# A change to a kernel

A Trainium2 kernel in Tile for eight cores. Each change is traced through the code before it is run; then its result is given, and at the end why.

## The inputs

From the reference program:

~~~python
kernel_name = 'mk_perceiver_d1_seqx_r4_7905e2'
~~~

The reference program's inputs, by name, type and shape, before any split over the cores:

~~~text
x: bfloat16 [2, 256, 256]
ctx_1024: bfloat16 [2, 4096, 256]
L0_xattn_Wq: bfloat16 [256, 256]
L0_xattn_bq: bfloat16 [256]
L0_xattn_Wk: bfloat16 [256, 256]
L0_xattn_bk: bfloat16 [256]
L0_xattn_Wv: bfloat16 [256, 256]
L0_xattn_bv: bfloat16 [256]
L0_xattn_Wo: bfloat16 [256, 256]
L0_xattn_bo: bfloat16 [256]
L0_attn_W_kv: bfloat16 [256, 64]
L0_attn_g_kv: bfloat16 [64]
L0_attn_W_kdec: bfloat16 [64, 256]
L0_attn_W_vdec: bfloat16 [64, 256]
L0_attn_W_q: bfloat16 [256, 128]
L0_attn_W_qdec: bfloat16 [128, 256]
L0_attn_W_krope: bfloat16 [256, 512]
L0_attn_W_qrope: bfloat16 [128, 512]
L0_attn_W_o: bfloat16 [256, 256]
L0_ffn_router_W: bfloat16 [256, 8]
L0_ffn_router_b: bfloat16 [8]
L0_ffn_W1: bfloat16 [8, 256, 1024]
L0_ffn_b1: bfloat16 [8, 1024]
L0_ffn_W2: bfloat16 [8, 1024, 256]
L0_ffn_b2: bfloat16 [8, 256]
~~~

## The kernel

This version passes the check below. Parts that the changes do not touch are left out, as marked.

~~~python
import numpy as np
import concourse.bass as bass
from concourse import mybir
I32 = mybir.dt.int32
F32 = mybir.dt.float32
BF = mybir.dt.bfloat16
AF = mybir.ActivationFunctionType
OP = mybir.AluOpType
AX = mybir.AxisListType
G8 = [list(range(8))]
def input_shard_spec():
    return {
# ... lines 13 to 15 left out
def bc(ap, dim, n):
    shp = list(ap.shape)
    shp[dim] = n
    return ap.broadcast_to(shp)
def _tables():
# ... lines 21 to 25 left out
    for j in range(4):
# ... lines 27 to 29 left out
        for kt in range(2):
            k = kt * 128 + np.arange(128)[:, None]
            q = j * 64 + np.arange(64)[None, :]
            t[j, :, 2 + kt, :] = (k <= q)
    return t
LIMIT = 75.0
def kernel(tc, ins, outs):
    from contextlib import ExitStack
    with ExitStack() as es:
        _body(tc, ins, outs[0], es)
def _body(tc, ins, out, es):
# ... lines 41 to 44 left out
    pool = es.enter_context(tc.sbuf_pool(name="sb", bufs=1))
    loop = es.enter_context(ExitStack())
    pp = loop.enter_context(tc.sbuf_pool(name="pp", bufs=8))
    pro = ExitStack()
    psP = pro.enter_context(tc.psum_pool(name="psP", bufs=1))
    auxpool = [psP]
    PE, ACT, DVE = mybir.EngineType.PE, mybir.EngineType.Activation, mybir.EngineType.DVE
    def sb(shape, dt, name):
        return pool.tile(shape, dt, name=name)
    def aux(shape, dt):
        return auxpool[0].tile(shape, dt, name="aux", tag="aux")
    vcopy = nc.vector.tensor_copy
    acopy = nc.scalar.copy
# ... lines 58 to 69 left out
    def ctxld(a, n):
        nc.sync.dma_start(ctx_sb[:, a:a + n, :],
                          ctx_d[0, bass.ds(j_s * 1024 + 128 * a, 128 * n), :].rearrange("(t p) c -> p t c", p=128))
    braw = sb([128, 6], BF, "braw")
    def bld(n, k):
        with nc.allow_non_contiguous_dma(reason="bias columns"):
# ... lines 76 to 85 left out
    nc.sync.dma_start(bvb[:], bc(W("xattn_bv")[:].rearrange("(a c) -> a c", a=1), 0, 128))
    pid = nc.partition_id()
    b4 = (pid // 4) * 4
    ident = sb([128, 128], BF, "ident")
    nc.gpsimd.memset(ident[:], 0.0)
    nc.gpsimd.affine_select(out=ident[:], in_=ident[:], compare_op=OP.not_equal, fill=1.0, base=0,
# ... lines 92 to 95 left out
    w1 = sb([128, 8, 2, 1024], BF, "w1")
# ... lines 97 to 100 left out
    tab_t = sb([128, 4, 64], F32, "tab_t")
    def w1ld(e):
        nc.sync.dma_start(w1[:, e], W("ffn_W1")[e].rearrange("(k p) f -> p k f", p=128))
    small = [lambda: nc.sync.dma_start(x_own[:], x_d[0, bass.ds(j_s * 64, 64), :]),
             lambda: nc.sync.dma_start(tab_t[:], tab[bass.ds(j_s, 1)].rearrange("a p k t -> (a p) k t"))]
    def wload(name, k, n, part=128):
        t = sb([part, k, n], BF, "w_" + name)
        small.append(lambda: nc.sync.dma_start(t[:], W("attn_" + name)[:, :].rearrange("(k p) n -> p k n", p=part)))
        return t
    def rowload(name, n, parts):
        t = sb([parts, n], BF, "r_" + name)
        small.append(lambda: nc.sync.dma_start(t[:], bc(W(name)[:].rearrange("(a c) -> a c", a=1), 0, parts)))
        return t
    w_krope = wload("W_krope", 2, 512)
    w_qrope = wload("W_qrope", 1, 512)
    w_kv = wload("W_kv", 2, 64)
    w_q = wload("W_q", 2, 128)
    w_qdec = wload("W_qdec", 1, 256)
    w_o = wload("W_o", 2, 256)
    w_kdec = wload("W_kdec", 1, 256, 64)[:, 0, :]
    w_vdec = wload("W_vdec", 1, 256, 64)[:, 0, :]
# ... lines 122 to 125 left out
    small.append(lambda: nc.sync.dma_start(rw[:], W("ffn_router_W")[:, :].rearrange("(k p) n -> p k n", p=128)))
    b1 = sb([8, 1024], BF, "b1")
    small.append(lambda: nc.sync.dma_start(b1[:], W("ffn_b1")[:, :]))
    b2 = sb([8, 256], BF, "b2")
    small.append(lambda: nc.sync.dma_start(b2[:], W("ffn_b2")[:, :]))
    big = [lambda e=e: w1ld(e) for e in range(8)] + [lambda e=e: w2ld(e) for e in range(3)]
    while big or small:
        for _ in range(2):
            if small:
                small.pop(0)()
        if big:
            big.pop(0)()
    def ln(dst, src, st, mv, lnv, rs):
        nc.vector.bn_stats(st, src)
        nc.vector.bn_aggr(mv, st)
        nc.scalar.activation(lnv, mv[:, 1:2], AF.Ln, bias=epsT[:mv.shape[0], 0:1])
        nc.scalar.activation(rs, lnv, AF.Exp, scale=-0.5)
        nc.vector.tensor_scalar(dst, src, mv[:, 0:1], rs, OP.subtract, OP.mult)
    def tr4(ps, raw):
        for o in range(2):
            for i in range(2):
                nc.tensor.transpose(ps[:, i, o * 128:(o + 1) * 128], raw[:, o, i * 128:(i + 1) * 128], ident[:])
    wkT = sb([128, 2, 256], BF, "wkT")
    wqT = sb([128, 2, 256], BF, "wqT")
    xh = sb([128, 2, 256], BF, "xh")
    st0 = sb([128, 2, 6], F32, "st0")
    mv0 = sb([128, 2, 2], F32, "mv0")
    lv0 = sb([128, 2], F32, "lv0")
    rs0 = sb([128, 2], F32, "rs0")
    xhT = sb([128, 2, 256], BF, "xhT")
    ctxT = sb([128, 2, 1024], BF, "ctxT")
    KT = sb([128, 2, 1024], BF, "KT")
    Vx = sb([128, 8, 16, 32], BF, "Vx")
    nc.gpsimd.memset(Vx[:, :, :, 16:32], 0.0)
    nc.gpsimd.memset(Vx[:, :, :, 16:17], 1.0)
    Qbd = sb([128, 2, 2, 256], BF, "Qbd")
    hmask = sb([128, 2], F32, "hmask")
    bcol = sb([128, 8], F32, "bcol")
    zt = sb([128, 512], BF, "zt")
    manual = ExitStack()
    manual.enter_context(tc.manual_schedule(engines={PE, ACT, DVE}))
    bnk = lambda n, dt: psP.tile([128, 2, 256], dt, name=n, tag=n)
    wkp, wqp, xhp, cxp = [bnk(n, BF) for n in ("wkp", "wqp", "xhp", "cxp")]
    warm = psP.tile([128, 512], F32, name="warm", tag="warm")
# ... lines 170 to 179 stand in the diff
        nc.vector.bn_aggr(mv0[:, t, :], st0[:, t, :])
    tr4(wkp, wraw["Wk"])
    tr4(wqp, wraw["Wq"])
    nc.scalar.activation(lv0[:], mv0[:, :, 1], AF.Ln, bias=epsT[:, 0:1])
    nc.scalar.activation(rs0[:], lv0[:], AF.Exp, scale=-0.5)
    for t in range(2):
        nc.vector.tensor_scalar(xh[:, t, :], x_sb[:, t, :], mv0[:, t, 0:1], rs0[:, t:t + 1], OP.subtract, OP.mult)
    vcopy(wkT[:], wkp[:])
    tr4(cxp, ctx_sb[:, 0:2, :])
    warmup(2, 256)
    acopy(wqT[:], wqp[:])
    acopy(ctxT[:, :, 0:256], cxp[:])
    tr4(xhp, xh)
    warmup(2, 256)
    nc.vector.tensor_reduce(hmask[:], ident[:].rearrange("p (g h f) -> p h g f", h=2, f=16), AX.XY, OP.add)
    nc.vector.tensor_copy(bcol[:, 0:4], braw[:, 0:4])
    for hf in range(2):
        nc.vector.tensor_tensor(bcol[:, 4 + 2 * hf:6 + 2 * hf], bc(bcol[:, hf:hf + 1], 1, 2), hmask[:], OP.mult)
    vcopy(xhT[:], xhp[:])
    def do_ctxT(a, n):
        ps = aux([128, 2, n * 128], BF)
        for c in range(2):
            for t in range(n):
                nc.tensor.transpose(ps[:, c, t * 128:(t + 1) * 128], ctx_sb[:, a + t, c * 128:(c + 1) * 128], ident[:])
        vcopy(ctxT[:, :, a * 128:(a + n) * 128], ps[:])
    def do_KT(hf, a, n, ps=None, act=False):
        if ps is None:
            ps = aux([128, n * 128], F32)[:]
        sl = slice(a * 128, (a + n) * 128)
        for c in range(2):
            nc.tensor.matmul(ps, wkT[:, c, hf * 128:(hf + 1) * 128], ctxT[:, c, sl], start=(c == 0), stop=(c == 1))
        if act:
            nc.scalar.activation(KT[:, hf, sl], ps, AF.Identity, bias=bcol[:, 2 + hf:3 + hf])
        else:
            nc.vector.tensor_scalar(KT[:, hf, sl], ps, bcol[:, 2 + hf:3 + hf], None, OP.add)
    def do_Q(hf, ps=None):
        if ps is None:
            ps = [aux([128, 256], F32)]
        edges = [0, 256] if len(ps) == 1 else [0, 176, 256]
        for k in range(len(ps)):
            sl = slice(edges[k], edges[k + 1])
# ... lines 221 to 223 left out
            if k == 0:
                nc.vector.scalar_tensor_tensor(Qbd[:, hf, :, sl], bc(ps[k][:, 0:w].unsqueeze(1), 1, 2), bcol[:, hf:hf + 1],
                                               bc(hmask[:].unsqueeze(2), 2, w), OP.add, OP.mult)
            else:
                for hh in range(2):
                    nc.scalar.activation(Qbd[:, hf, hh, sl], ps[k][:, 0:w], AF.Identity, bias=bcol[:, 4 + 2 * hf + hh:5 + 2 * hf + hh], scale=hmask[:, hh:hh + 1])
    do_KT(0, 0, 2, ktp[:], act=True)
    do_Q(0, [qp[0], qp[1]])
    warmup(5, 256)
    cmask = sb([128, 8], BF, "cmask")
    rmask = sb([128, 4], BF, "rmask")
    sel = sb([128, 128], BF, "sel")
    nc.vector.tensor_reduce(cmask[:], ident[:].rearrange("p (g f) -> p g f", f=16), AX.X, OP.max)
    nc.vector.tensor_reduce(rmask[:], ident[:].rearrange("p (g f) -> p g f", f=32), AX.X, OP.max)
    nc.vector.tensor_copy(sel[:].rearrange("p (c m) -> p c m", m=32), bc(ident[:, 16:128:32].unsqueeze(2), 2, 32))
    manual.close()
    pro.close()
    psS = loop.enter_context(tc.psum_pool(name="psS", bufs=2))
    psA = loop.enter_context(tc.psum_pool(name="psA", bufs=1))
    psX = loop.enter_context(tc.psum_pool(name="psX", bufs=3))
# ... lines 244 to 246 left out
    woT = sb([128, 4, 256], BF, "woT")
    nc.gpsimd.memset(wop[:, :, :, 16:32], 0.0)
    nc.gpsimd.tensor_copy(wop[:, :, :, 0:16], wraw["Wo"][:].rearrange("p o (h d) -> p o h d", d=16))
    def do_woT():
        for half in range(2):
            ps = aux([128, 2, 256], BF)
            for g in range(2):
                for o in range(2):
                    G = half * 2 + g
                    nc.tensor.transpose(ps[:, g, o * 128:(o + 1) * 128], wop[:, o, 4 * G:4 * G + 4, :].rearrange("p h d -> p (h d)"), ident[:])
            vcopy(woT[:, 2 * half:2 * half + 2, :], ps[:])
    def do_wT(dst, n):
        ps = aux([128, 2, 256], BF)
        tr4(ps, wraw[n])
        vcopy(dst[:], ps[:])
    def vevac(dst, ps):
        hd = lambda a: a.rearrange("p (h d) -> p h d", d=16)
        nc.vector.tensor_tensor(dst, hd(ps[:]), hd(bvb[:]), OP.add)
    def do_V(kt):
        ps = aux([128, 256], F32)
        for c in range(2):
            nc.tensor.matmul(ps[:], ctxT[:, c, kt * 128:(kt + 1) * 128], wvT[:, c, :], start=(c == 0), stop=(c == 1))
        vevac(Vx[:, kt, :, 0:16], ps)
    sends = [sb([128, 8, 129], BF, "send0"), sb([128, 8, 128], BF, "send1")]
    recvs = [sb([128, 16, 129], BF, "recv0"), sb([128, 16, 128], BF, "recv1")]
    for t_ in sends:
        nc.gpsimd.memset(t_[:], 0.0)
    accs = {}
    banks = [(hf, kt, g) for hf in range(2) for kt in range(8) for g in range(4)]
    trip = [banks[i:i + 2] for i in range(0, 64, 2)]
    def scores(t):
        n = len(trip[t])
        s = psS.tile([128, 2, 512], F32, name="S", tag="S")
        for i, (hf, kt, g) in enumerate(trip[t]):
            nc.tensor.matmul(s[:, i, :], KT[32 * g:32 * g + 32, hf, kt * 128:(kt + 1) * 128],
                             Qbd[32 * g:32 * g + 32, hf, :, :], start=True, stop=True)
        p = pp.tile([128, 2, 512], BF, name="P", tag="P")
        nc.scalar.activation(p[:, 0:n, :].rearrange("p a b -> p (a b)"), s[:, 0:n, :].rearrange("p a b -> p (a b)"), AF.Exp, scale=0.25)
        return p
    def evac(hf):
        a = accs[hf]
        o = sends[hf][:, bass.ds(b4, 4), 0:128].rearrange("p j (g t) -> p g j t", g=2)
        (vcopy if hf == 0 else acopy)(o, a[:].rearrange("p g (j t) -> p g j t", j=4))
    def av(t, p):
        hf, kt, g = trip[t][0]
        gp = g // 2
        if kt == 0 and gp == 0:
            accs[hf] = psA.tile([128, 2, 256], F32, name="acc", tag="acc")
        for c in range(4):
            nc.tensor.matmul(accs[hf][32 * c:32 * c + 32, gp, :], Vx[:, kt, hf * 8 + gp * 4 + c, :],
                             p[:, c // 2, (c % 2) * 256:(c % 2) * 256 + 256],
                             start=(kt == 0 and gp == 0), stop=(kt == 7), skip_group_check=True)
        if kt == 7 and gp == 1:
            evac(hf)
            exchange(hf)
    def exchange(hf):
        r = recvs[hf][:, 0:8, :]
        with tc.collective(replica_groups=G8, shared_outs=[r], sems=1) as cc:
            n = cc.remote_dma_broadcast_einops(r, sends[hf][:], remote_sem=cc.sems[0], rearrange="R p S f -> S p R f")
            cc.wait_inc(cc.sems[0], n, acquire=[r])
    kmax = sb([128, 2], F32, "kmax")
    kb = sb([128, 2, 8], BF, "kb")
    absQ = sb([128, 2, 2, 256], BF, "absQ")
    bnd = sb([128, 1], BF, "bnd")
    def bound1(hf):
        nc.vector.scalar_tensor_tensor(absQ[:, hf], Qbd[:, hf], -1.0, Qbd[:, hf], OP.mult, OP.max)
        nc.vector.tensor_reduce(kmax[:, hf:hf + 1], KT[:, hf, :], AX.X, OP.max, apply_absolute_value=True)
        nc.vector.tensor_scalar(kb[:, hf, :], cmask[:], kmax[:, hf:hf + 1], None, OP.mult)
    def bound2():
        ps = aux([128, 2, 2, 8], F32)
        for qt in range(2):
            for hf in range(2):
# ... lines 319 to 325 stand in the diff
        1: [lambda: do_KT(0, 2, 2), lambda: do_wT(wvT, "Wv")],
        2: [lambda: do_V(0)],
        3: [lambda: do_KT(0, 4, 4)],
        4: [A(0), A(1)],
        5: [lambda: do_V(1), lambda: do_V(2)],
        6: [A(2), A(3), A(4), A(5)],
        7: [lambda: do_V(3), lambda: do_V(4)],
        8: [A(6), A(7)],
        9: [lambda: do_KT(1, 0, 4), lambda: bound1(0)],
        10: [A(8), A(9)],
        11: [lambda: do_KT(1, 4, 4)],
        12: [lambda: do_V(5), lambda: do_Q(1)],
        13: [lambda: do_V(6), lambda: bound1(1)],
# ... lines 339 to 352 stand in the diff
    rd = sb([128, 2, 128], F32, "rd")
    OT = sb([128, 2, 128], BF, "OT")
    x1 = sb([64, 256], F32, "x1")
    xb = sb([64, 256], F32, "xb")
    ones = sb([128, 128], BF, "ones")
    nc.gpsimd.memset(ones[:], 1.0)
    flag = sb([1, 2], I32, "flag")
    okc = sb([128, 2], BF, "okc")
    bmx = sb([128, 2], F32, "bmx")
    def combine(hf, off, act):
        ps = aux([128, 128], F32)
        for r in range(4):
            nc.tensor.matmul(ps[:], sel[:], recvs[hf][:, bass.ds(off + r, 1), 0:128].rearrange("p r f -> p (r f)"), start=(r == 0), stop=(r == 3))
        nc.vector.tensor_reduce(sm[:, hf, :], recvs[hf][:, bass.ds(off, 4), 0:128].rearrange("p r f -> p f r"), AX.X, OP.add)
        if act:
            nc.scalar.activation(rd[:, hf, :], ps[:], AF.Ln)
            nc.scalar.activation(rd[:, hf, :], rd[:, hf, :], AF.Exp, scale=-1.0)
# ... lines 370 to 377 stand in the diff
    def ldflag(i, val):
        return nc.values_load(flag[0:1, i:i + 1], min_val=0, max_val=val)
    def late_loads():
# ... lines 381 to 391 stand in the diff
            for f in plan[t]:
                f()
# ... lines 394 to 399 stand in the diff
        for kk in range(k):
            dv = d[:, kk, :].rearrange("p (h t f) -> p h t f", t=2, f=16)
# ... lines 402 to 409 stand in the diff
    nc.gpsimd.tensor_copy(identf[:], ident[:])
    iota8 = sb([64, 8], F32, "iota8")
    nc.gpsimd.iota(iota8[:], pattern=[[1, 8]], base=0, channel_multiplier=0, allow_small_or_imprecise_dtypes=True)
    nc.gpsimd.tensor_add(xb[:], x_own[:], bob[:])
    def negm(dst, mx, fb):
        nm = fb.tile([64, 16], F32, name="nm", tag="nm")
        nc.vector.tensor_scalar(nm[:], mx[:], -1.0, None, OP.mult)
        nc.vector.tensor_tensor(dst[:], bc(nm[:].unsqueeze(2), 2, 64), bc(ident[0:64, 0:64].unsqueeze(1), 1, 16), OP.mult)
    def cross_fallback(fb):
        Qo = fb.tile([128, 2, 2, 64], BF, name="Qo")
        vcopy(Qo[:], Qbd[:, :, :, bass.ds((pid % 4) * 64, 64)])
        mxq = fb.tile([64, 16], F32, name="mxq")
        nc.vector.memset(mxq[:], -1e30)
        nmx = fb.tile([64, 16, 64], BF, name="nmx")
        osum = fb.tile([128, 4, 64], F32, name="osum")
        nc.vector.memset(osum[:], 0.0)
        cch = fb.tile([128, 4, 256], BF, name="cch")
        cTf = fb.tile([128, 2, 512], BF, name="cTf")
        KTf = fb.tile([128, 2, 512], BF, name="KTf")
        Vf = fb.tile([128, 4, 16, 32], BF, name="Vf")
        mxc = fb.tile([64, 16], F32, name="mxc")
        nc.gpsimd.memset(Vf[:], 0.0)
        nc.gpsimd.memset(Vf[:, :, :, 16:17], 1.0)
        def chunk(c):
            nc.sync.dma_start(cch[:], ctx_d[0, bass.ds(c * 512, 512), :].rearrange("(t p) c -> p t c", p=128))
            ps = aux([128, 2, 512], BF)
            for d in range(2):
                for t in range(4):
                    nc.tensor.transpose(ps[:, d, t * 128:(t + 1) * 128], cch[:, t, d * 128:(d + 1) * 128], ident[:])
            vcopy(cTf[:], ps[:])
            for hf in range(2):
                ps = aux([128, 512], F32)
                for d in range(2):
                    nc.tensor.matmul(ps[:], wkT[:, d, hf * 128:(hf + 1) * 128], cTf[:, d, :], start=(d == 0), stop=(d == 1))
                nc.vector.tensor_scalar(KTf[:, hf, :], ps[:], bcol[:, 2 + hf:3 + hf], None, OP.add)
        with tc.For_i(0, 8) as c:
            chunk(c)
            for h in range(16):
                hf, g, hh = h // 8, (h % 8) // 2, h % 2
                ps = aux([64, 512], F32)
                nc.tensor.matmul(ps[:], Qo[32 * g:32 * g + 32, hf, hh, :], KTf[32 * g:32 * g + 32, hf, :], start=True, stop=True)
                nc.vector.tensor_reduce(mxc[:, h:h + 1], ps[:], AX.X, OP.max)
            nc.vector.tensor_tensor(mxq[:], mxq[:], mxc[:], OP.max)
        negm(nmx, mxq, fb)
        with tc.For_i(0, 8) as c:
            chunk(c)
            for t in range(4):
                ps = aux([128, 256], F32)
                for d in range(2):
                    nc.tensor.matmul(ps[:], cTf[:, d, t * 128:(t + 1) * 128], wvT[:, d, :], start=(d == 0), stop=(d == 1))
                vevac(Vf[:, t, :, 0:16], ps)
            a = psA.tile([128, 4, 64], F32, name="acc", tag="acc")
            for kt in range(4):
                for hf in range(2):
                    s = aux([128, 512], F32)
                    nc.tensor.matmul(s[:], ones[0:64, :], nmx[:, hf * 8:hf * 8 + 8, :].rearrange("p h t -> p (h t)"), start=True, stop=False, skip_group_check=True)
                    for g in range(4):
                        nc.tensor.matmul(s[:, g * 128:(g + 1) * 128], KTf[32 * g:32 * g + 32, hf, kt * 128:(kt + 1) * 128],
                                         Qo[32 * g:32 * g + 32, hf, :, :], start=False, stop=True, skip_group_check=True)
                    p = pp.tile([128, 8, 64], BF, name="Pf", tag="P")
                    nc.scalar.activation(p[:].rearrange("p h t -> p (h t)"), s[:], AF.Exp, scale=0.25)
                    for h in range(8):
                        c4, G = h % 4, hf * 2 + h // 4
                        nc.tensor.matmul(a[32 * c4:32 * c4 + 32, G, :], Vf[:, kt, hf * 8 + h, :], p[:, h, :],
                                         start=(kt == 0 and G == 0), stop=(kt == 3), skip_group_check=True)
            nc.vector.tensor_tensor(osum[:], osum[:], a[:], OP.add)
        for hf in range(2):
            for s0 in (8, 12):
                nc.vector.memset(recvs[hf][:, s0:s0 + 4, :], 0.0)
                vcopy(recvs[hf][:, s0, 0:128], osum[:, hf * 2:hf * 2 + 2, :].rearrange("p g t -> p (g t)"))
        combine(0, 8, False)
    with tc.sbuf_pool(name="fb", bufs=1) as fb:
# ... lines 482 to 535 stand in the diff
        n = cc.remote_dma_broadcast_einops(krA[:], kr[:].rearrange("p m t -> p (m t)"), remote_sem=cc.sems[0], repeat="R p f -> S p R f")
# ... lines 537 to 685 stand in the diff
    nc.vector.tensor_tensor(lg[:], ps[:], rb[:], OP.add)
    mx8 = sb([64, 8], F32, "mx8")
    nc.vector.max(mx8[:], lg[:])
    ix8 = sb([64, 8], mybir.dt.uint32, "ix8")
    nc.vector.max_index(ix8[:], mx8[:], lg[:])
    ixf = sb([64, 1], F32, "ixf")
# ... lines 692 to 740 stand in the diff
    nc.vector.scalar_tensor_tensor(y[:], ps[:], gate[:, 0:1], x2[:], OP.mult, OP.add)
    yA = sb([64, 8, 256], BF, "yA")
    with tc.collective(replica_groups=G8, shared_outs=[yA[:]], sems=1) as cc:
        n = cc.remote_dma_broadcast_einops(yA[:], y[:], remote_sem=cc.sems[0], repeat="R p f -> S p R f")
        cc.wait_inc(cc.sems[0], n, acquire=[yA[:]])
    nc.sync.dma_start(out[:, :, :].rearrange("b (j p) c -> p (b j) c", p=64), yA[:])
~~~

## The check

Each version is built for the chip and then run in the instruction-level simulator with its race detector on. The run must end, and the outputs must be finite and agree with the reference within bounds. A version can fail by a data race, a semaphore race, a deadlock, NaN or inf, wrong values, a read of memory that it has not written, or a refusal by the build. The simulator fills memory that was never written with NaN and refuses most reads of bytes that still belong to an earlier tile. Tile gives a tile its slot at its first write; tiles of one tag take their slots in the order in which the code first writes them, while other ready work may be reordered; a deadlock over slots is found when the kernel is built. The race detector takes semaphore waits and drains, with what follows from them, as order. Queue order serves between TensorE's matmuls and transposes, except in the row-tile case below; on another engine it does not order a compute instruction's write after an earlier compute instruction's read, whatever the distance. It also counts as data races, when nothing orders them, two engines on one PSUM bank and 32-partition quadrant, reads included; two matmuls from different row tiles of one tiling mode into one bank and quadrant; and two Pool instructions in which different Q7 cores both read or both write the same 16 partitions, the cores being counted from each operand's start partition. A wait on an engine's compute instruction covers its earlier compute instructions. Most reads of SBUF or PSUM bytes last written under another tensor's name are refused, padding included.

## Change 1, to the kernel above

~~~diff
--- before.py
+++ after.py
@@ -170,10 +170,10 @@
     ktp = psP.tile([128, 256], F32, name="ktp", tag="ktp")
     qp = [psP.tile([128, 256], F32, name="qp%d" % k, tag="qp%d" % k) for k in range(2)]
     nc.vector.memset(zt[:], 0.0)
-    def warmup(k, n=512):
+    def warmup(k, n, dst=None):
         for _ in range(k):
-            nc.tensor.matmul(warm[:, 0:n], zt[:, 0:128], zt[:, 0:n], start=True, stop=True)
-    warmup(6)
+            nc.tensor.matmul((warm[:] if dst is None else dst)[:, 0:n], zt[:, 0:128], zt[:, 0:n], start=True, stop=True)
+    warmup(6, 512)
     for t in range(2):
         nc.vector.bn_stats(st0[:, t, :], x_sb[:, t, :])
     for t in range(2):
@@ -319,7 +319,7 @@
                 for hh in range(2):
                     nc.tensor.matmul(ps[:, qt, hf, :], absQ[:, hf, hh, qt * 128:(qt + 1) * 128], kb[:, hf, :], start=(hh == 0), stop=(hh == 1))
         nc.vector.tensor_reduce(bnd[:], ps[:], AX.XYZ, OP.max)
-        nc.gpsimd.tensor_copy(sends[0][:, :, 128:129], bc(bnd[:].unsqueeze(1), 1, 8))
+        nc.vector.tensor_copy(sends[0][:, :, 128:129], bc(bnd[:].unsqueeze(1), 1, 8))
     A = lambda k: (lambda: av(k, P.pop(k)))
     plan = {
         0: [lambda: do_ctxT(2, 2), lambda: do_ctxT(4, 4)],
@@ -339,14 +339,16 @@
         14: [A(10), A(11), A(12)],
         15: [lambda: do_V(7)],
         16: [bound2, A(13), A(14)],
-        17: [A(15), A(16)],
+        17: [A(15)],
         18: [],
-        19: [A(17)],
+        19: [],
+        20: [A(16), A(17), A(18)],
         23: [A(21), lambda: late_loads()],
-        27: [A(25), lambda: early()],
+        25: [A(23), lambda: early1()],
+        28: [A(26), lambda: early2()],
     }
     nT = len(trip)
-    for t in range(20, nT - 1):
+    for t in range(21, nT - 1):
         plan.setdefault(t, [A(t - 2)])
     P = {}
     sm = sb([128, 2, 128], F32, "sm")
@@ -370,8 +372,7 @@
         else:
             nc.vector.reciprocal(rd[:, hf, :], ps[:])
         nc.vector.tensor_tensor(OT[:, hf, :], sm[:, hf, :], rd[:, hf, :], OP.mult)
-    def mkflag(i, scale, val, n):
-        nc.vector.tensor_scalar(okc[0:n, i:i + 1], bmx[0:n, i:i + 1], scale, LIMIT, OP.mult, OP.is_le)
+    def mkflag(i, val, n):
         ps = aux([1, 1], F32)
         nc.tensor.matmul(ps[:], okc[0:n, i:i + 1], ones[0:n, 0:1], start=True, stop=True)
         nc.vector.tensor_scalar(flag[:, i:i + 1], ps[:], n - 0.5, float(val), OP.is_lt, OP.mult)
@@ -381,11 +382,13 @@
         vcopy(w2[0:1, 3:8, 0, 0], P[22][0:1, 0, 0:5])
         for e in range(3, 8):
             w2ld(e)
-    def early():
+    def early1():
         nc.vector.tensor_reduce(bmx[:, 0:1], recvs[0][:, bass.ds(b4, 4), 128], AX.X, OP.max)
+        nc.vector.tensor_scalar(okc[:, 0:1], bmx[:, 0:1], 0.25, LIMIT, OP.mult, OP.is_le)
         combine(0, b4, False)
-        mkflag(0, 0.25, 8, 128)
-    with tc.manual_schedule(engines={PE}):
+    def early2():
+        mkflag(0, 8, 128)
+    with tc.manual_schedule(engines={PE, DVE}):
         P[0] = scores(0)
         for t in range(nT - 1):
             P[t + 1] = scores(t + 1)
@@ -394,6 +397,8 @@
         for k in range(nT - 3, nT):
             av(k, P.pop(k))
         do_woT()
+        wtile = psS.tile([128, 2, 512], F32, name="S", tag="S")
+        warmup(10, 256, wtile[:, 0, :])
     w_krot = sb([128, 2, 512], BF, "w_krot")
     w_qrot = sb([128, 1, 512], BF, "w_qrot")
     for (d, s_, k) in ((w_krot, w_krope, 2), (w_qrot, w_qrope, 1)):
@@ -402,8 +407,14 @@
             sv = s_[:, kk, :].rearrange("p (h t f) -> p h t f", t=2, f=16)
             nc.gpsimd.tensor_scalar(dv[:, :, 0, :], sv[:, :, 1, :], -1.0, None, OP.mult)
             nc.gpsimd.tensor_copy(dv[:, :, 1, :], sv[:, :, 0, :])
-    causal = sb([128, 2, 64], BF, "causal")
-    nc.gpsimd.tensor_copy(causal[:], tab_t[:, 2:4, :])
+    cneg = sb([128, 2, 64], BF, "cneg")
+    nc.gpsimd.tensor_scalar(cneg[:], tab_t[:, 2:4, :], 1.0, 30000.0, OP.subtract, OP.mult)
+    rmF = sb([128, 4, 64], BF, "rmF")
+    nc.gpsimd.tensor_copy(rmF[:], bc(rmask[:].unsqueeze(2), 2, 64))
+    cmF = sb([128, 8, 64], BF, "cmF")
+    nc.gpsimd.tensor_copy(cmF[:], bc(cmask[:].unsqueeze(2), 2, 64))
+    V2 = sb([128, 2, 16, 17], BF, "V2")
+    nc.gpsimd.memset(V2[:, :, :, 16:17], 1.0)
     rwf = sb([128, 2, 8], F32, "rwf")
     nc.gpsimd.tensor_copy(rwf[:], rw[:])
     identf = sb([128, 128], F32, "identf")
@@ -482,54 +493,83 @@
         bad0 = ldflag(0, 8)
         with tc.If(bad0 > 0):
             cross_fallback(fb)
-    combine(1, b4 + bad0, True)
-    ps = aux([64, 256], F32)
-    for G in range(4):
-        nc.tensor.matmul(ps[:], OT[:, G // 2, (G % 2) * 64:(G % 2) * 64 + 64], woT[:, G, :], start=(G == 0), stop=(G == 3))
-    nc.vector.tensor_tensor(x1[:], ps[:], xb[:], OP.add)
+    m2 = tc.manual_schedule(engines={PE, ACT, DVE})
+    with m2:
+        wo_ps = aux([64, 256], F32)
+        wo_mm = lambda G: nc.tensor.matmul(wo_ps[:], OT[:, G // 2, (G % 2) * 64:(G % 2) * 64 + 64], woT[:, G, :], start=(G == 0), stop=(G == 3))
+        wo_mm(0)
+        wo_mm(1)
+        combine(1, b4 + bad0, True)
+        warmup(4, 256, wtile[:, 0, :])
+        wo_mm(2)
+        wo_mm(3)
+        nc.vector.tensor_tensor(x1[:], wo_ps[:], xb[:], OP.add)
     loop.close()
     pp = es.enter_context(tc.sbuf_pool(name="p3", bufs=2))
     pool = es.enter_context(tc.sbuf_pool(name="late", bufs=1))
-    psT = es.enter_context(tc.psum_pool(name="psT", bufs=8))
+    psT = es.enter_context(tc.psum_pool(name="psT", bufs=2))
+    psW = es.enter_context(tc.psum_pool(name="psW", bufs=1))
+    psQ = es.enter_context(tc.psum_pool(name="psQ", bufs=4))
     auxpool[0] = psT
+    sq = lambda shape, dt: psQ.tile(shape, dt, name="s", tag="s")
+    wt2 = psW.tile([128, 512], F32, name="wt2")
+    keep = lambda k, n=256: warmup(k, n, wt2[:])
+    es.enter_context(tc.manual_schedule(engines={PE, ACT, DVE}))
     st = sb([64, 3, 6], F32, "st")
     mv = sb([64, 3, 2], F32, "mv")
     lv = sb([64, 4], F32, "lv")
     rs = sb([64, 4], F32, "rs")
     xh1 = sb([64, 256], BF, "xh1")
+    keep(8)
     ln(xh1[:], x1[:], st[:, 0, :], mv[:, 0, :], lv[:, 0:1], rs[:, 0:1])
-    ps = aux([128, 2, 64], BF)
+    ps = sq([128, 2, 64], BF)
     for c in range(2):
         nc.tensor.transpose(ps[:, c, :], xh1[:, c * 128:(c + 1) * 128], ident[0:64, 0:64])
     x1T = sb([128, 2, 64], BF, "x1T")
     vcopy(x1T[:], ps[:])
-    kvp = aux([64, 64], F32)
+    keep(1)
+    kvp = sq([64, 64], F32)
     for c in range(2):
         nc.tensor.matmul(kvp[:], x1T[:, c, :], w_kv[:, c, :], start=(c == 0), stop=(c == 1))
-    rp = aux([128, 2, 4, 64], F32)
-    for v, w in enumerate((w_krope, w_krot)):
+    rps = []
+    for w in (w_krope, w_krot):
+        rp = sq([128, 4, 64], F32)
+        rps.append(rp)
         for m in range(4):
             for c in range(2):
-                nc.tensor.matmul(rp[:, v, m, :], w[:, c, m * 128:(m + 1) * 128], x1T[:, c, :], start=(c == 0), stop=(c == 1))
+                nc.tensor.matmul(rp[:, m, :], w[:, c, m * 128:(m + 1) * 128], x1T[:, c, :], start=(c == 0), stop=(c == 1))
+    qcp = aux([128, 64], F32)
+    for c in range(2):
+        nc.tensor.matmul(qcp[:], w_q[:, c, :], x1T[:, c, :], start=(c == 0), stop=(c == 1))
     junk = sb([64, 64], F32, "junk")
     ssq = sb([64, 1], F32, "ssq")
     nc.scalar.activation(junk[:], kvp[:], AF.Square, accum_out=ssq[:])
     nc.scalar.activation(lv[:, 1:2], ssq[:], AF.Ln, scale=1.0 / 64, bias=epsT[0:64, 1:2])
     nc.scalar.activation(rs[:, 1:2], lv[:, 1:2], AF.Exp, scale=-0.5)
+    qcT = sb([128, 64], BF, "qcT")
+    acopy(qcT[:], qcp[:])
+    cosb = bc(tab_t[:, 0:1, :], 1, 4)
+    sinb = bc(tab_t[:, 1:2, :], 1, 4)
+    def rope(dst, src, nm):
+        t1 = sb([128, 4, 64], BF, nm + "a")
+        t2 = sb([128, 4, 64], BF, nm + "b")
+        nc.vector.tensor_tensor(t1[:], src[0][:], cosb, OP.mult)
+        nc.vector.tensor_tensor(t2[:], src[1][:], sinb, OP.mult)
+        nc.vector.tensor_add(dst, t1[:], t2[:])
+    kr = sb([128, 4, 64], BF, "kr")
+    rope(kr[:], rps, "kr")
     cbar = sb([64, 64], BF, "cbar")
     nc.vector.scalar_tensor_tensor(cbar[:], kvp[:], rs[:, 1:2], gkv[:], OP.mult, OP.mult)
-    def rope(dst, src, tmpn):
-        t1 = sb([128, 4, 64], F32, tmpn + "a")
-        t2 = sb([128, 4, 64], F32, tmpn + "b")
-        nc.vector.tensor_tensor(t1[:], src[:, 0], bc(tab_t[:, 0:1, :], 1, 4), OP.mult)
-        nc.vector.tensor_tensor(t2[:], src[:, 1], bc(tab_t[:, 1:2, :], 1, 4), OP.mult)
-        nc.vector.tensor_add(dst, t1[:], t2[:])
-    kr = sb([128, 4, 64], BF, "kr")
-    rope(kr[:], rp, "kr")
-    ps = aux([64, 64], BF)
-    nc.tensor.transpose(ps[:], cbar[:], ident[0:64, 0:64])
+    rqs = []
+    for w in (w_qrope, w_qrot):
+        rq = sq([128, 4, 64], F32)
+        rqs.append(rq)
+        for m in range(4):
+            nc.tensor.matmul(rq[:, m, :], w[:, 0, m * 128:(m + 1) * 128], qcT[:], start=True, stop=True)
+    ctp = aux([64, 64], BF)
+    nc.tensor.transpose(ctp[:], cbar[:], ident[0:64, 0:64])
     cT = sb([64, 64], BF, "cT")
-    acopy(cT[:], ps[:])
+    acopy(cT[:], ctp[:])
     krA = sb([128, 8, 256], BF, "krA")
     cTA = sb([64, 8, 64], BF, "cTA")
     with tc.collective(replica_groups=G8, shared_outs=[krA[:], cTA[:]], sems=2) as cc:
@@ -537,149 +577,159 @@
         n2 = cc.remote_dma_broadcast_einops(cTA[:], cT[:], remote_sem=cc.sems[1], repeat="R p f -> S p R f")
         cc.wait_inc(cc.sems[0], n, acquire=[krA[:]])
         cc.wait_inc(cc.sems[1], n2, acquire=[cTA[:]])
-    ps = aux([128, 64], F32)
-    for c in range(2):
-        nc.tensor.matmul(ps[:], w_q[:, c, :], x1T[:, c, :], start=(c == 0), stop=(c == 1))
-    qcT = sb([128, 64], BF, "qcT")
-    acopy(qcT[:], ps[:])
-    rq = aux([128, 2, 4, 64], F32)
-    for v, w in enumerate((w_qrope, w_qrot)):
-        for m in range(4):
-            nc.tensor.matmul(rq[:, v, m, :], w[:, 0, m * 128:(m + 1) * 128], qcT[:], start=True, stop=True)
+    qdp = aux([128, 2, 64], F32)
+    for m in range(2):
+        nc.tensor.matmul(qdp[:, m, :], w_qdec[:, 0, m * 128:(m + 1) * 128], qcT[:], start=True, stop=True)
+    qc2 = sb([128, 2, 64], BF, "qc2")
+    acopy(qc2[:], qdp[:])
     qr = sb([128, 4, 64], BF, "qr")
-    rope(qr[:], rq, "qr")
+    rope(qr[:], rqs, "qr")
     Qr = sb([128, 4, 4, 64], BF, "Qr")
-    for m in range(4):
-        nc.vector.tensor_tensor(Qr[:, m], bc(qr[:, m:m + 1, :], 1, 4), bc(rmask[:].unsqueeze(2), 2, 64), OP.mult)
-    ps = aux([128, 2, 64], F32)
+    Qc = sb([128, 2, 8, 64], BF, "Qc")
+    nc.vector.tensor_tensor(Qr[:], bc(qr[:].unsqueeze(2), 2, 4), bc(rmF[:].unsqueeze(1), 1, 4), OP.mult)
+    nc.vector.tensor_tensor(Qc[:], bc(qc2[:].unsqueeze(2), 2, 8), bc(cmF[:].unsqueeze(1), 1, 2), OP.mult)
+    aqr = sb([128, 4, 64], BF, "aqr")
+    aqc = sb([128, 2, 64], BF, "aqc")
+    nc.vector.scalar_tensor_tensor(aqr[:], qr[:], -1.0, qr[:], OP.mult, OP.max)
+    nc.vector.scalar_tensor_tensor(aqc[:], qc2[:], -1.0, qc2[:], OP.mult, OP.max)
+    S = {}
+    for kt in range(2):
+        for m in range(2):
+            S[kt, m] = sq([128, 512], F32)
+            nc.tensor.matmul(S[kt, m][:], ident[:], bc(cneg[:, kt:kt + 1, :], 1, 8), start=True, stop=False, skip_group_check=True)
+    keep(4)
+    krK = lambda kt, m: krA[:, bass.ds(b4 + 2 * kt, 2), m * 64:(m + 1) * 64]
+    cTB = cTA[:, bass.ds(b4, 4), :].rearrange("p r t -> p (r t)")
+    def rope_scores(kt, m, first=False):
+        for r in range(2):
+            nc.tensor.matmul(S[kt, m][:, r * 256:(r + 1) * 256], krK(kt, 2 * m + r), Qr[:, 2 * m + r].rearrange("p h t -> p (h t)"),
+                             start=False, stop=False, skip_group_check=True)
+    kcB = sb([128, 2, 256], BF, "kcB")
+    def content(kt, m):
+        nc.tensor.matmul(S[kt, m][:], kcB[:, m, kt * 128:(kt + 1) * 128], Qc[:, m].rearrange("p h t -> p (h t)"), start=False, stop=True, skip_group_check=True)
+    rope_scores(0, 0)
+    rope_scores(0, 1)
     for m in range(2):
-        nc.tensor.matmul(ps[:, m, :], w_qdec[:, 0, m * 128:(m + 1) * 128], qcT[:], start=True, stop=True)
-    qc2 = sb([128, 2, 64], BF, "qc2")
-    acopy(qc2[:], ps[:])
-    Qc = sb([128, 2, 8, 64], BF, "Qc")
-    for m in range(2):
-        nc.vector.tensor_tensor(Qc[:, m], bc(qc2[:, m:m + 1, :], 1, 8), bc(cmask[:].unsqueeze(2), 2, 64), OP.mult)
-    krB = sb([128, 4, 256], BF, "krB")
-    for m in range(4):
-        vcopy(krB[:, m, :].rearrange("p (r t) -> p r t", t=64), krA[:, bass.ds(b4, 4), m * 64:(m + 1) * 64])
-    cTB = sb([64, 256], BF, "cTB")
-    acopy(cTB[:].rearrange("p (r t) -> p r t", t=64), cTA[:, bass.ds(b4, 4), :])
-    ps = aux([128, 2, 256], F32)
-    for m in range(2):
-        nc.tensor.matmul(ps[:, m, :], w_kdec[:, m * 128:(m + 1) * 128], cTB[:], start=True, stop=True)
-    kcB = sb([128, 2, 256], BF, "kcB")
-    vcopy(kcB[:], ps[:])
-    V2 = sb([128, 2, 16, 17], BF, "V2")
-    nc.gpsimd.memset(V2[:, :, :, 16:17], 1.0)
-    ps = aux([128, 2, 256], F32)
+        ps = aux([128, 256], F32)
+        nc.tensor.matmul(ps[:], w_kdec[:, m * 128:(m + 1) * 128], cTB, start=True, stop=True)
+        (vcopy if m == 0 else acopy)(kcB[:, m, :], ps[:])
+    rope_scores(1, 0)
+    rope_scores(1, 1)
+    content(0, 0)
+    content(0, 1)
     for kt in range(2):
-        nc.tensor.matmul(ps[:, kt, :], cTB[:, kt * 128:(kt + 1) * 128], w_vdec, start=True, stop=True)
-    acopy(V2[:, :, :, 0:16], ps[:].rearrange("p k (h d) -> p k h d", d=16))
+        ps = aux([128, 256], F32)
+        nc.tensor.matmul(ps[:], cTA[:, bass.ds(b4 + 2 * kt, 2), :].rearrange("p r t -> p (r t)"), w_vdec, start=True, stop=True)
+        vcopy(V2[:, kt, :, 0:16], ps[:].rearrange("p (h d) -> p h d", d=16))
+    content(1, 0)
+    content(1, 1)
     P2 = sb([128, 2, 16, 64], BF, "P2")
     sc2 = float(1.0 / np.sqrt(np.float32(48.0)))
+    a2 = aux([64, 16, 17], F32)
+    def av2(kt, m):
+        for h in range(8 * m, 8 * m + 8):
+            nc.tensor.matmul(a2[:, h, :], P2[:, kt, h, :], V2[:, kt, h, :], start=(kt == 0 and h == 0), stop=(kt == 1), skip_group_check=True)
     for kt in range(2):
-        s = [aux([128, 512], F32) for _ in range(2)]
-        ks = slice(kt * 128, kt * 128 + 128)
         for m in range(2):
-            nc.tensor.matmul(s[m][:], kcB[:, m, ks], Qc[:, m].rearrange("p h t -> p (h t)"), start=True, stop=False, skip_group_check=True)
-            for r in range(2):
-                nc.tensor.matmul(s[m][:, r * 256:(r + 1) * 256], krB[:, 2 * m + r, ks], Qr[:, 2 * m + r].rearrange("p h t -> p (h t)"),
-                                 start=False, stop=True, skip_group_check=True)
-        for m in range(2):
-            nc.scalar.activation(P2[:, kt, 8 * m:8 * m + 8, :].rearrange("p h t -> p (h t)"), s[m][:], AF.Exp, scale=sc2)
-            nc.vector.tensor_tensor(P2[:, kt, 8 * m:8 * m + 8, :], P2[:, kt, 8 * m:8 * m + 8, :], bc(causal[:, kt:kt + 1, :], 1, 8), OP.mult)
-    a2 = aux([64, 16, 17], F32)
-    first = True
-    for kt in range(2):
-        for h in range(16):
-            nc.tensor.matmul(a2[:, h, :], P2[:, kt, h, :], V2[:, kt, h, :], start=first, stop=(kt == 1), skip_group_check=True)
-            first = False
+            nc.scalar.activation(P2[:, kt, 8 * m:8 * m + 8, :].rearrange("p h t -> p (h t)"), S[kt, m][:], AF.Exp, scale=sc2)
+            av2(kt, m)
+    kmr = sb([128, 4], F32, "kmr")
+    kmc = sb([128, 2], F32, "kmc")
+    kbr = sb([128, 4, 4], BF, "kbr")
+    kbc = sb([128, 2, 8], BF, "kbc")
+    nc.vector.tensor_reduce(kmr[:], krA[:, bass.ds(b4, 4), :].rearrange("p r (m t) -> p m r t", m=4), AX.XY, OP.max, apply_absolute_value=True)
+    nc.vector.tensor_reduce(kmc[:], kcB[:], AX.X, OP.max, apply_absolute_value=True)
+    nc.vector.tensor_tensor(kbr[:], bc(kmr[:].unsqueeze(2), 2, 4), bc(rmask[:].unsqueeze(1), 1, 4), OP.mult)
+    nc.vector.tensor_tensor(kbc[:], bc(kmc[:].unsqueeze(2), 2, 8), bc(cmask[:].unsqueeze(1), 1, 2), OP.mult)
+    bps = aux([64, 16], F32)
+    for m in range(2):
+        nc.tensor.matmul(bps[:, m * 8:m * 8 + 8], aqc[:, m, :], kbc[:, m, :], start=(m == 0), stop=False, skip_group_check=True)
+    for m in range(4):
+        nc.tensor.matmul(bps[:, m * 4:m * 4 + 4], aqr[:, m, :], kbr[:, m, :], start=False, stop=True, skip_group_check=True)
     rd2 = sb([64, 16], F32, "rd2")
     O2 = sb([64, 16, 16], BF, "O2")
     O2f = O2[:].rearrange("p h d -> p (h d)")
     O2T = sb([128, 2, 64], BF, "O2T")
     x2 = sb([64, 256], F32, "x2")
-    def finish_x2(a2):
+    def finish_x2(a2, mid=None):
         nc.vector.reciprocal(rd2[:], a2[:, :, 16])
         nc.vector.tensor_tensor(O2[:], a2[:, :, 0:16], bc(rd2[:].unsqueeze(2), 2, 16), OP.mult)
-        ps = aux([128, 2, 64], BF)
+        if mid:
+            mid(0)
+        ps = sq([128, 2, 64], BF)
         for c in range(2):
             nc.tensor.transpose(ps[:, c, :], O2f[:, c * 128:(c + 1) * 128], ident[0:64, 0:64])
+        if mid:
+            mid(1)
         vcopy(O2T[:], ps[:])
-        ps = aux([64, 256], F32)
+        ps = sq([64, 256], F32)
         for c in range(2):
             nc.tensor.matmul(ps[:], O2T[:, c, :], w_o[:, c, :], start=(c == 0), stop=(c == 1))
+        if mid:
+            mid(2)
         nc.vector.tensor_tensor(x2[:], ps[:], x1[:], OP.add)
-    kmr = sb([128, 4], F32, "kmr")
-    kmc = sb([128, 2], F32, "kmc")
-    nc.vector.tensor_reduce(kmr[:], krB[:], AX.X, OP.max, apply_absolute_value=True)
-    nc.vector.tensor_reduce(kmc[:], kcB[:], AX.X, OP.max, apply_absolute_value=True)
-    aqr = sb([128, 4, 64], BF, "aqr")
-    aqc = sb([128, 2, 64], BF, "aqc")
-    nc.vector.scalar_tensor_tensor(aqr[:], qr[:], -1.0, qr[:], OP.mult, OP.max)
-    nc.vector.scalar_tensor_tensor(aqc[:], qc2[:], -1.0, qc2[:], OP.mult, OP.max)
-    kbr = sb([128, 4, 4], BF, "kbr")
-    kbc = sb([128, 2, 8], BF, "kbc")
-    nc.gpsimd.tensor_tensor(kbr[:], bc(kmr[:].unsqueeze(2), 2, 4), bc(rmask[:].unsqueeze(1), 1, 4), OP.mult)
-    nc.gpsimd.tensor_tensor(kbc[:], bc(kmc[:].unsqueeze(2), 2, 8), bc(cmask[:].unsqueeze(1), 1, 2), OP.mult)
-    bps = aux([64, 16], F32)
-    for m in range(2):
-        nc.tensor.matmul(bps[:, m * 8:m * 8 + 8], aqc[:, m, :], kbc[:, m, :], start=(m == 0), stop=False, skip_group_check=True)
-    for m in range(4):
-        nc.tensor.matmul(bps[:, m * 4:m * 4 + 4], aqr[:, m, :], kbr[:, m, :], start=False, stop=True, skip_group_check=True)
-    nc.vector.tensor_reduce(bmx[0:64, 1:2], bps[:], AX.X, OP.max)
-    mkflag(1, sc2, 1, 64)
+    def mid(k):
+        if k == 0:
+            nc.vector.tensor_reduce(bmx[0:64, 1:2], bps[:], AX.X, OP.max)
+            nc.vector.tensor_scalar(okc[0:64, 1:2], bmx[0:64, 1:2], sc2, LIMIT, OP.mult, OP.is_le)
+            keep(2)
+        elif k == 1:
+            mkflag(1, 1, 64)
+            keep(1)
+        else:
+            keep(2)
+    keep(2)
+    finish_x2(a2, mid)
     bad1 = ldflag(1, 1)
-    finish_x2(a2)
     def self_fallback():
-        ps = aux([64, 2, 128], BF)
+        mneg = sb([64, 256], F32, "mneg")
+        ps = sq([64, 2, 128], BF)
         for kt in range(2):
-            nc.tensor.transpose(ps[:, kt, :], causal[:, kt, :], ident[:])
-        mneg = sb([64, 256], F32, "mneg")
-        nc.vector.tensor_scalar(mneg[:], ps[:].rearrange("p a b -> p (a b)"), 1.0, 1e30, OP.subtract, OP.mult)
+            nc.tensor.transpose(ps[:, kt, :], cneg[:, kt, :], ident[:])
+        nc.vector.tensor_scalar(mneg[:], ps[:].rearrange("p a b -> p (a b)"), 1e25, None, OP.mult)
         mx2 = sb([64, 16], F32, "mx2")
         for h in range(16):
-            ps = aux([64, 256], F32)
-            nc.tensor.matmul(ps[:], Qc[:, h // 8, h % 8, :], kcB[:, h // 8, :], start=True, stop=False)
-            nc.tensor.matmul(ps[:], Qr[:, h // 4, h % 4, :], krB[:, h // 4, :], start=False, stop=True)
+            ps = sq([64, 256], F32)
+            nc.tensor.matmul(ps[:], Qc[:, h // 8, h % 8, :], kcB[:, h // 8, :], start=True, stop=False, skip_group_check=True)
+            for kt in range(2):
+                nc.tensor.matmul(ps[:, kt * 128:(kt + 1) * 128], Qr[:, h // 4, h % 4, :], krK(kt, h // 4), start=False, stop=True, skip_group_check=True)
             ms = pp.tile([64, 256], F32, name="ms", tag="ms")
             nc.vector.tensor_tensor(ms[:], ps[:], mneg[:], OP.add)
             nc.vector.tensor_reduce(mx2[:, h:h + 1], ms[:], AX.X, OP.max)
         nm2 = sb([64, 16, 64], BF, "nm2")
         negm(nm2, mx2, pp)
+        a3 = aux([64, 16, 17], F32)
         for kt in range(2):
             ks = slice(kt * 128, kt * 128 + 128)
             for m in range(2):
-                s = aux([128, 512], F32)
-                nc.tensor.matmul(s[:], ones[0:64, :], nm2[:, m * 8:m * 8 + 8, :].rearrange("p h t -> p (h t)"), start=True, stop=False, skip_group_check=True)
-                nc.tensor.matmul(s[:], kcB[:, m, ks], Qc[:, m].rearrange("p h t -> p (h t)"), start=False, stop=False, skip_group_check=True)
+                sx = sq([128, 512], F32)
+                nc.tensor.matmul(sx[:], ones[0:64, :], nm2[:, m * 8:m * 8 + 8, :].rearrange("p h t -> p (h t)"), start=True, stop=False, skip_group_check=True)
+                nc.tensor.matmul(sx[:], kcB[:, m, ks], Qc[:, m].rearrange("p h t -> p (h t)"), start=False, stop=False, skip_group_check=True)
                 for r in range(2):
-                    nc.tensor.matmul(s[:, r * 256:(r + 1) * 256], krB[:, 2 * m + r, ks], Qr[:, 2 * m + r].rearrange("p h t -> p (h t)"),
+                    nc.tensor.matmul(sx[:, r * 256:(r + 1) * 256], krK(kt, 2 * m + r), Qr[:, 2 * m + r].rearrange("p h t -> p (h t)"),
                                      start=False, stop=True, skip_group_check=True)
-                sc = pp.tile([128, 512], F32, name="sc", tag="sc")
-                nc.vector.tensor_scalar(sc[:], s[:], 400.0, None, OP.min)
+                sc = pp.tile([128, 8, 64], F32, name="sc", tag="sc")
+                nc.vector.tensor_scalar(sc[:].rearrange("p h t -> p (h t)"), sx[:], 400.0, None, OP.min)
+                nc.vector.tensor_tensor(sc[:], sc[:], bc(cneg[:, kt:kt + 1, :], 1, 8), OP.add)
                 pv = P2[:, kt, 8 * m:8 * m + 8, :]
-                nc.scalar.activation(pv.rearrange("p h t -> p (h t)"), sc[:], AF.Exp, scale=sc2)
-                nc.vector.tensor_tensor(pv, pv, bc(causal[:, kt:kt + 1, :], 1, 8), OP.mult)
-        a3 = aux([64, 16, 17], F32)
-        first = True
-        for kt in range(2):
-            for h in range(16):
-                nc.tensor.matmul(a3[:, h, :], P2[:, kt, h, :], V2[:, kt, h, :], start=first, stop=(kt == 1), skip_group_check=True)
-                first = False
+                nc.scalar.activation(pv, sc[:], AF.Exp, scale=sc2)
+                for h in range(8 * m, 8 * m + 8):
+                    nc.tensor.matmul(a3[:, h, :], P2[:, kt, h, :], V2[:, kt, h, :], start=(kt == 0 and h == 0), stop=(kt == 1), skip_group_check=True)
         finish_x2(a3)
     with tc.If(bad1 > 0):
         self_fallback()
+    keep(8)
     xh2 = sb([64, 256], F32, "xh2")
     ln(xh2[:], x2[:], st[:, 1, :], mv[:, 1, :], lv[:, 2:3], rs[:, 2:3])
-    ps = aux([128, 2, 64], F32)
+    xh2b = sb([64, 256], BF, "xh2b")
+    acopy(xh2b[:], xh2[:])
+    ps = sq([128, 2, 64], F32)
     for c in range(2):
         nc.tensor.transpose(ps[:, c, :], xh2[:, c * 128:(c + 1) * 128], identf[0:64, 0:64])
     x2Tf = sb([128, 2, 64], F32, "x2Tf")
     vcopy(x2Tf[:], ps[:])
-    x2T = sb([128, 2, 64], BF, "x2T")
-    acopy(x2T[:], ps[:])
-    ps = aux([64, 8], F32)
+    keep(2)
+    ps = sq([64, 8], F32)
     for c in range(2):
         nc.tensor.matmul(ps[:], x2Tf[:, c, :], rwf[:, c, :], start=(c == 0), stop=(c == 1))
     lg = sb([64, 8], F32, "lg")
@@ -692,49 +742,57 @@
     vcopy(ixf[:], ix8[:, 0:1])
     oh = sb([64, 8], BF, "oh")
     nc.vector.tensor_scalar(oh[:], iota8[:], ixf[:, 0:1], None, OP.is_equal)
+    ohd = sb([64, 8, 64], BF, "ohd")
+    keep(8)
+    xg = sb([128, 2, 8, 64], BF, "xg")
+    xps = [sq([128, 8, 64], F32) for _ in range(2)]
+    for q in range(2):
+        es_ = slice(4 * q, 4 * q + 4)
+        nc.vector.tensor_tensor(ohd[:, es_], bc(oh[:, es_].unsqueeze(2), 2, 64), bc(ident[0:64, 0:64].unsqueeze(1), 1, 4), OP.mult)
+        for c in range(2):
+            nc.tensor.matmul(xps[c][:, es_, :].rearrange("p e t -> p (e t)"), xh2b[:, c * 128:(c + 1) * 128], ohd[:, es_].rearrange("p e t -> p (e t)"), start=True, stop=True)
+    otp = sq([8, 64], BF)
+    nc.tensor.transpose(otp[:], oh[:], ident[0:64, 0:64])
+    obp = sq([128, 8, 64], F32)
+    nc.tensor.matmul(obp[:].rearrange("p e t -> p (e t)"), ones[0:64, :], ohd[:].rearrange("p e t -> p (e t)"), start=True, stop=True)
+    ohT = sb([8, 64], BF, "ohT")
+    OHB = sb([128, 8, 64], BF, "OHB")
     nmx = sb([64, 1], F32, "nmx")
+    acopy(xg[:, 0], xps[0][:])
+    vcopy(xg[:, 1], xps[1][:])
+    vcopy(ohT[:], otp[:])
+    acopy(OHB[:], obp[:])
     nc.vector.tensor_scalar(nmx[:], mx8[:, 0:1], -1.0, None, OP.mult)
     ee = sb([64, 8], F32, "ee")
-    es_ = sb([64, 1], F32, "es_")
-    nc.scalar.activation(ee[:], lg[:], AF.Exp, bias=nmx[:, 0:1], accum_out=es_[:])
+    esum = sb([64, 1], F32, "esum")
+    nc.scalar.activation(ee[:], lg[:], AF.Exp, bias=nmx[:, 0:1], accum_out=esum[:])
     gate = sb([64, 1], F32, "gate")
-    nc.vector.reciprocal(gate[:], es_[:])
-    ohd = sb([64, 8, 64], BF, "ohd")
-    nc.vector.tensor_tensor(ohd[:], bc(oh[:].unsqueeze(2), 2, 64), bc(ident[0:64, 0:64].unsqueeze(1), 1, 8), OP.mult)
-    ps = aux([128, 8, 64], F32)
-    nc.tensor.matmul(ps[:].rearrange("p e t -> p (e t)"), ones[0:64, :], ohd[:].rearrange("p e t -> p (e t)"), start=True, stop=True)
-    OHB = sb([128, 8, 64], BF, "OHB")
-    acopy(OHB[:], ps[:])
-    ps = aux([8, 64], BF)
-    nc.tensor.transpose(ps[:], oh[:], ident[0:64, 0:64])
-    ohT = sb([8, 64], BF, "ohT")
-    vcopy(ohT[:], ps[:])
-    xg = sb([128, 2, 8, 64], BF, "xg")
-    for c in range(2):
-        nc.vector.tensor_tensor(xg[:, c], bc(x2T[:, c:c + 1, :], 1, 8), OHB[:], OP.mult)
+    nc.vector.reciprocal(gate[:], esum[:])
+    keep(2)
     hT = sb([128, 8, 64], BF, "hT")
-    for hb in range(2):
-        ps = aux([128, 4, 64], F32)
-        for cc_ in range(4):
-            f = hb * 4 + cc_
-            nc.tensor.matmul(ps[:, cc_, :], b1[:, f * 128:(f + 1) * 128], ohT[:], start=True, stop=False)
-            for e in range(8):
-                for c in range(2):
-                    nc.tensor.matmul(ps[:, cc_, :], w1[:, e, c, f * 128:(f + 1) * 128], xg[:, c, e, :], start=False, stop=(e == 7 and c == 1))
-        nc.scalar.activation(hT[:, hb * 4:hb * 4 + 4, :], ps[:], AF.Relu)
     hm = sb([128, 8, 8, 64], BF, "hm")
+    for fp in range(4):
+        ps = sq([128, 2, 64], F32)
+        for k in range(2):
+            f = fp * 2 + k
+            for c in range(2):
+                for e in range(8):
+                    nc.tensor.matmul(ps[:, k, :], w1[:, e, c, f * 128:(f + 1) * 128], xg[:, c, e, :], start=(c == 0 and e == 0), stop=False)
+            nc.tensor.matmul(ps[:, k, :], b1[:, f * 128:(f + 1) * 128], ohT[:], start=False, stop=True)
+        nc.scalar.activation(hT[:, 2 * fp:2 * fp + 2, :], ps[:], AF.Relu)
+        for f in (2 * fp, 2 * fp + 1):
+            nc.vector.tensor_tensor(hm[:, f], bc(hT[:, f:f + 1, :], 1, 8), OHB[:], OP.mult)
     yps = [aux([128, 64], F32) for _ in range(2)]
     for d in range(2):
         nc.tensor.matmul(yps[d][:], b2[:, d * 128:(d + 1) * 128], ohT[:], start=True, stop=False)
     for f in range(8):
-        nc.vector.tensor_tensor(hm[:, f], bc(hT[:, f:f + 1, :], 1, 8), OHB[:], OP.mult)
         for e in range(8):
             for d in range(2):
                 nc.tensor.matmul(yps[d][:], w2[:, e, f, d * 128:(d + 1) * 128], hm[:, f, e, :], start=False, stop=(f == 7 and e == 7))
     yT = sb([128, 2, 64], F32, "yT")
     vcopy(yT[:, 0], yps[0][:])
     acopy(yT[:, 1], yps[1][:])
-    ps = aux([64, 256], F32)
+    ps = sq([64, 256], F32)
     for d in range(2):
         nc.tensor.transpose(ps[:, d * 128:(d + 1) * 128], yT[:, d], identf[:])
     y = sb([64, 256], BF, "y")
~~~

### Trace

1. Hunks in order.
   - `warmup` gains `dst`; `n` becomes mandatory.
   - The `sends[0]` column-128 copy moves from Pool to DVE.
   - `plan` moves A(16), A(17), A(18) to trip 20 and splits `early` into `early1` (25) and `early2` (28). The loop is now manual for PE and DVE.
   - `wtile` (psS tag "S") is a warm-up target.
   - `causal` becomes `cneg`; `rmF`, `cmF` and `V2` enter pool "sb".
   - The output projection is split around `combine(1)`.
   - The late PSUM pools become psT(2), psW(1), psQ(4), manual for PE, ACT and DVE to the end.
   - Self attention puts the mask in PSUM and reads `krA`/`cTA` directly. The router and FFN are reordered, with `xg` made by matmul.

2. Warm-ups. Printed calls all pass `n`: `warmup(6, 512)`, `warmup(2, 256)`, `warmup(5, 256)`. `wtile[:, 0, :]` is [128,512], cut to 256 columns. `zt` is memset by DVE before use. Nobody reads `wtile` or `wt2`, so their contents cannot matter. Banks: psS 2×2, psA 1, psX 3 make 8; late, 2+1+4 make 7. Closed.

3. P slots (`bufs=8`). At t=4, P0..P5 are live (6). At t=14, P10..P15 (6), then three go. At t=17, P15..P18, and A(15) goes. At t=20, P16..P21 (6), then A(16..18) leaves three. From 21 the default A(t-2) runs: 21→A19, 22→A20, 23→A21, 25→A23, 28→A26, 30→A28. The tail does 29, 30, 31. Every trip is popped once. `late_loads` at 23 reads P[22], popped only at 24. Never more than eight are live.

4. Does `exchange(0)` still follow `bound2`? hf=0 is trips 0..15, and trip 15 holds kt=7, gp=1. `bound2` is at 16 and A(15) at 17, so column 128 of `sends[0]` is written before the broadcast. A(16) opens a new `acc` in the one psA slot after `evac(0)`, which is earlier in program order. No cycle.

5. `early1` makes PE and DVE wait for `recvs[0]` at trip 25. Could that lock the cores? Each core's send takes its data from its own trips 0..15 and `bound2`, not from a receive. All sends happen, so the waits end. `okc[:, 0:1]` is written at 25 and read by `mkflag(0, 8, 128)` at 28; `ones` is a Pool memset.

6. The projection. `wo_ps` is opened by G=0 and G=1, then `combine(1)` writes another psX slot and the warm-ups write the psS bank. `first_mm` clears bits only in its own bank, by the Trainium skill's PSUM page, so G=2 and G=3 still add onto `wo_ps`. `OT[:, 0]` is final after the fallback branch.

7. psQ slots, by first write: ps, kvp, rp0, rp1, rq0, rq1, S00, S01, S10, S11. rq0 can take the slot of ps, read into `x1T`. rq1 can take the slot of rp0, read by `rope(kr...)`, which is written earlier. The four S tiles can take the slots of rp1 (read by `rope(kr...)`), kvp (last read by `cbar`), and rq0, rq1 (read by `rope(qr...)`), all read earlier. No sq tile is taken until `finish_x2`, after the four Exps. Later, xps×2, otp and obp fill the four slots, and the copies free them before the `fp` loop.

8. psT slots with two bufs: qcp, ctp, qdp, kc0, kc1, V0, V1, a2, bps, flag, yps×2. Does the flag's tile find both slots held by a2 and bps? a2's last reads are `reciprocal` and the `O2` product, both before `mid(0)`; bps is reduced in `mid(0)`; the flag matmul is in `mid(1)`. A slot is free. In the fallback a3 takes the slot bps left. Every release depends on earlier program text, so in-order engines do not cycle.

9. Accumulation in S. `matmul(S[kt, m][:], ident[:], bc(cneg...), start=True` covers all 512 columns, setting the bits. The rope matmuls add 256-column halves, and `content` adds all 512. Masked entries get about -30000; times sc2 (0.144) this is near -4300, so Exp gives 0. Mask orientation is [key, query], as in `tab_t[:, 2:4, :]`. Values agree with the old multiply.

10. `krK` as stationary operand is [128,2,64] with a row step of 256: 128 columns of ranks b4+2kt and b4+2kt+1, the same keys as the old `krB` slice. Its highest rank is 4+2+1=7, in range. Partitions come from dim 0 and the rest are element steps, which the SBUF page allows. A 3-D moving operand with 2-D output already appears in `scores`; a 3-D stationary one does not, so the builder's acceptance is a residual uncertainty. `cTB` rows are contiguous, so its rearrange is valid.

11. DVE operands. `Qr[:]` uses three free dims with steps (64,0,1) and (0,64,1); the DVE page gives `tensor_tensor` three 3-D patterns, and partitions are carried apart. The products read `rmF` and `cmF`, written whole by Pool. `rope` reads one PSUM tensor and one SBUF table. `kmr` reduces (r, t) of a 3-free-dim view over the group's four ranks.

12. `V2[..., 16:17]` is a Pool memset and columns 0:16 are the vcopy for each kt, so `av2` reads only written bytes. In `a2` only kt=0, h=0 clears; the other heads at kt=0 find clear bits and overwrite, and kt=1 adds. The new Pool operations all start at partition 0, so the cores stay on their own partitions.

13. FFN. `xps[c][d,e,t]` = xh2b[t,d]·oh[t,e], equal to the old product. The second start on that bank clears bits only; the q=0 data is complete. In the `fp` loop the k=0 group closes with the b1 matmul before k=1 starts, so clearing does no harm. The mixed K=8 and K=128 matmuls into one bank are of different tiling modes, not two row tiles of one mode.

14. Leftover names: `causal`, `krB`, `x2T` and `early` have no printed reader. `es_` is now a slice and the sum is `esum`; the ExitStack `es` is untouched. SBUF growth beside the loop is rmF 512 + cmF 1024 + V2 1088 bytes, small. bf16 rope temporaries add rounding of about one bf16 step before a bf16 result; a router flip from that is possible but unlikely.

15. `tc.If(bad1 > 0)` now sits inside a manual schedule. The printed lines do not show the builder's rule on that. `bad1` is loaded after `mkflag`, and the branch's tiles come from pools with free slots.

16. No certain fault was found. The riskiest new access is the set of four S tiles filling psQ, closed by both `rope` calls preceding the first S matmul and no `sq` until `finish_x2`. Remaining risk is a build refusal (3-D stationary operand, branch in a manual schedule), then rounding. The forecast is a pass.

Verdict before the run: it passes the check (chance of passing: 75 in 100).

### Result

The version was refused by the build.

~~~text
AssertionError: matmul: the stationary operand (lhsT) lowers to [[2048, 128], [256, 2], [1, 64]], which must be a [K, M] pattern with exactly one free dimension (got 3 dims including the partition dim); slice or rearrange lhsT so its free dims merge (the compiler back end: "RHS AP can only have one free dimension")
~~~

## Trying a fix

Step 10 found this risk: `krK` gives the stationary operand 2048 (a `krA` row), 256 (rank step, 2 ranks) and 1 (64 tokens). Those free dims cannot merge; the fallback's `sx` matmul repeats the slip. A packed `krB` supplies one free dim to both, with no change to the matmuls.

~~~diff
--- before.py
+++ after.py
@@ -599,5 +599,8 @@
             nc.tensor.matmul(S[kt, m][:], ident[:], bc(cneg[:, kt:kt + 1, :], 1, 8), start=True, stop=False, skip_group_check=True)
     keep(4)
-    krK = lambda kt, m: krA[:, bass.ds(b4 + 2 * kt, 2), m * 64:(m + 1) * 64]
+    krB = sb([128, 4, 256], BF, "krB")
+    for m in range(4):
+        vcopy(krB[:, m, :].rearrange("p (r t) -> p r t", t=64), krA[:, bass.ds(b4, 4), m * 64:(m + 1) * 64])
+    krK = lambda kt, m: krB[:, m, kt * 128:(kt + 1) * 128]
     cTB = cTA[:, bass.ds(b4, 4), :].rearrange("p r t -> p (r t)")
     def rope_scores(kt, m, first=False):
~~~

Every `krK` use now lowers to 128 contiguous columns of `krB`, with the same ranks and keys. The four copies precede all rope score matmuls on in-order DVE and wait only for `krA`, so no cycle arises. `krB` costs 2048 bytes per partition. The stationary `cTA` slice is contiguous and should merge. The branch inside the manual schedule and other lines after the refused matmul remain untested, which holds the chance down. Chance of passing: 66 in 100.

The patched version passed the check.

The build now accepts the operand and the check passes, though the patched version was not run on a chip. The patch cures the fault. It gives up the direct read of `krA` in the rope scores, which now wait for four DVE copies; `kmr` still reads `krA` directly, and the matmuls still read `cTA` directly. The fallback's `sx` matmul is mended through the same lambda; its maximum pass used `krK` only as the moving operand, which the message does not refuse.

## Why change 1 failed

The rule comes from the message: a stationary operand may have exactly one free dimension after lowering. Two free dims of more than one element each merge into one only when the outer step equals the inner count times the inner step.

Before the change, `krB` protected these lines. The four copies packed the ranks next to each other, so the slice `krB[:, 2 * m + r, ks]` was already one run. The change dropped that copy.

On a chip. The build refuses this version, so no program exists and nothing reaches a chip.

The trace in hindsight. Step 10 went wrong in its weighing. It wrote down the deciding shape, "[128,2,64] with a row step of 256: 128 columns", found that a 3-D stationary operand appears nowhere else, and still left it as "a residual uncertainty". It tested the rank range and the partition rule, which this operand keeps, and did not ask whether the free dims merge. The next sentence of the same step made that test for `cTB` ("rows are contiguous, so its rearrange is valid"). The printed code gave a further sign: the `cTA` operands are flattened with `rearrange`, while `krK` is not. Step 16 named the refusal as a risk but ranked the psQ slots above it.

Step 1 says that the plan moves A(18) to trip 20, but the old default entry for trip 20 already put it there; only A(16) and A(17) move. That does not bear on the result. The branch inside the manual schedule, the doubt of step 15, was accepted by the build in the patched version.

To carry over. When a change drops a staging copy and feeds a slice straight to a matmul as lhsT, compute the slice's steps and check that its free dims merge into one run: between free dims of more than one element each, the outer step must equal the inner count times the inner step.
